# A change to a kernel

A Trainium2 kernel in raw Bass. Each change is traced through the code before it is run; then its result is given, and at the end why.

## The inputs

From the reference program:

~~~python
kernel_name = 'mk_prb_d1_jaxref_r8_ec2a3d'
~~~

The reference program's inputs, by name, type and shape:

~~~text
L0_attn_x: float32 [32, 256, 128]
L0_attn_w_down_q: float32 [64, 128]
L0_attn_w_down_kv: float32 [64, 128]
L0_attn_w_up_q: float32 [1024, 64]
L0_attn_w_up_k: float32 [1024, 64]
L0_attn_w_up_v: float32 [1024, 64]
L0_attn_w_out: float32 [128, 1024]
L0_attn_ln_scale: float32 [128]
L0_attn_ln_bias: float32 [128]
L0_ffn_W_fc: float32 [512, 128]
L0_ffn_W_proj: float32 [128, 512]
~~~

## The kernel

This version passes the check below. Parts that the changes do not touch are left out, as marked.

~~~python
from contextlib import ExitStack
import numpy as np
import concourse.bass as bass
from concourse import mybir
F32 = mybir.dt.float32
F32R = mybir.dt.float32r
ALU = mybir.AluOpType
ACT = mybir.ActivationFunctionType
AXIS_X = mybir.AxisListType.X
B, S, D = 32, 256, 128
H, DH, L = 16, 64, 64
F = 512
P = 128
TT = S // P
PAIRS = H // 2
STEPS = B * PAIRS
UNROLL = 2
BODY = UNROLL * PAIRS
FC = F // P
LN_EPS = 1e-5
BETA, THRESHOLD, NUM_STEPS = 0.9, 1.0, 5
LEAD = {"project": 12, "rope": 10, "scores": 8, "turn": 7, "multiply": 0}
FIRST = -LEAD["project"]
CHUNKS = PAIRS // 2
GROUP = 4
Q = P // 32
HEAD = 8
def done(n):
    return n + 1 + HEAD
def outside(n, end):
    return isinstance(n, int) and not 0 <= n < end
def spike_levels():
    f = np.float32
    def count(y):
        mem, fired, n = f(0), f(0), 0
        for _ in range(NUM_STEPS):
            mem = f(f(f(BETA) * mem) + y) - fired * f(THRESHOLD)
            fired = f(mem > f(THRESHOLD))
            n += int(fired)
        return n
    levels = []
    for k in range(NUM_STEPS):
        low, high = np.array([0.0, 4.0], f).view(np.int32)
        while high - low > 1:
            mid = np.int32((int(low) + int(high)) // 2)
            low, high = (mid, high) if count(mid.view(f)) <= k else (low, mid)
        levels.append(float(np.int32(low).view(f)))
    return levels
def build(nc, x, wup, wdown, wkv_t, wv, wo_t, ln_cols, wfc_t, wproj_t, rope, ident, sel, out):
    ctx = ExitStack()
    with ctx:
        def sb(name, shape, dt=F32):
            return ctx.enter_context(nc.sbuf_tensor(name, shape, dt))
        def pb(name, shape):
            return ctx.enter_context(nc.psum_tensor(name, shape, F32))
        def sem(name):
            return ctx.enter_context(nc.semaphore(name))
# ... lines 58 to 68 left out
        wvo_sb = sb("wvo_sb", [P, PAIRS, D])
# ... lines 70 to 74 left out
        ident_sb = sb("ident_sb", [P, P])
# ... lines 76 to 87 left out
        latent = sb("latent", [P, 2, 2, S], F32R)
        ckv = sb("ckv", [P, 2, TT, L])
        relu_sb = sb("relu_sb", [P, FC, S])
        count = sb("count", [P, 2, S])
        acc_t = sb("acc_t", [P, S])
        resid = sb("resid", [P, 2, TT * D])
        out_sb = sb("out_sb", [P, 2, TT, D])
        raw = sb("raw", [P, 2, 2, 2, S])
        partner = sb("partner", [P, 2, 2, 2, S])
# ... lines 97 to 99 left out
        rden = sb("rden", [P, TT, H])
        rden_hl = sb("rden_hl", [P, TT, P], F32R)
        rden_t = sb("rden_t", [P, S], F32R)
        sel_sb = sb("sel_sb", [P, PAIRS, P], F32R)
        prob = sb("prob", [P, 2, Q, 2, 2, TT, 32])
        u_raw = sb("u_raw", [P, PAIRS, S])
        u_n = sb("u_n", [P, PAIRS, S])
        ps_qk = pb("ps_qk", [P, 2, S])
        ps_s = pb("ps_s", [P, 2, 2, TT, S])
        ps_u = pb("ps_u", [P, 2, S])
        ps_a = pb("ps_a", [P, 512])
        ps_b = pb("ps_b", [P, 512])
        levels = spike_levels()
        w_first, w_later = sem("w_first"), sem("w_later")
        x_loaded = [sem(f"x_loaded{i}") for i in range(2)]
        stored = [sem(f"stored{i}") for i in range(2)]
# ... lines 116 to 125 left out
        rden_ready, rden_hi, rden_split = sem("rden_ready"), sem("rden_hi"), sem("rden_split")
        rt_ready, rt_evac = sem("rt_ready"), sem("rt_evac")
        bc_ready, u_norm = sem("bc_ready"), sem("u_norm")
        out_part = sem("out_part")
        acc_ready, fin_ready = sem("acc_ready"), sem("fin_ready")
        turn_done = sem("turn_done")
        moved = [sem(f"moved{i}") for i in range(2)]
        copied = [sem(f"copied{i}") for i in range(2)]
        u_ready = sem("u_ready")
        u_evac = sem("u_evac")
        stats_ready, moments_ready = sem("stats_ready"), sem("moments_ready")
        eps_ready, rstd_ready, shift_ready = sem("eps_ready"), sem("rstd_ready"), sem("shift_ready")
# ... lines 138 to 146 left out
        final_done = sem("final_done")
        LIF_OPS = NUM_STEPS
# ... lines 149 to 158 left out
        def start_counters(eng, who):
            for s in by_engine[who]:
                eng.sem_inc(s, HEAD)
# ... lines 162 to 170 left out
        FIRST_LOADED, LATER_LOADED = 16 * len(first_loads), 16 * len(later_loads)
# ... lines 172 to 174 left out
        def run(eng, prologue, step):
            prologue()
            for s in range(BODY + FIRST, BODY):
                step(-1, s)
            for s in range(BODY):
                step(0, s)
            with eng.Fori(1, B // UNROLL - 1) as i:
                for s in range(BODY):
                    step(i, s)
            for s in range(BODY):
                step(B // UNROLL - 1, s)
            for s in range(PAIRS):
                step(B // UNROLL, s)
        @block.sync
        def _(sp):
            def load_x(n, par):
                sp.dma_start(x_sb[:, par, :, :], x_v[n]).then_inc(x_loaded[par], 16)
            def store(b, par):
                sp.wait_ge(final_done, done(b))
                sp.dma_start(out_v[b], out_sb[:, par, :, :]).then_inc(stored[par], 16)
            def move(g, s):
                par = (s // GROUP) % 2
                sp.wait_ge(turn_done, done(g))
                sp.sem_inc(sp_waited, 1)
                sp.wait_ge(u_ready, done(g - 2 * GROUP))
                for rows in range(Q):
                    for block_of in range(Q):
                        sp.dma_start(gathered[32 * block_of:32 * block_of + 32, par, rows, :, :, :, :, :],
                                     turned[32 * rows:32 * rows + 32, par, block_of, :, :]).then_inc(moved[par], 16)
            def keep_residual(par):
                sp.dma_start(resid[:, par, :], xn_sb[:, par, :, :].rearrange("p t d -> p (t d)"))\
                    .then_inc(copied[par], 16)
            def prologue():
                load_x(0, 0)
                for dst, src in first_loads:
                    sp.dma_start(dst, src).then_inc(w_first, 16)
                load_x(1, 1)
                for dst, src in later_loads:
                    sp.dma_start(dst, src).then_inc(w_later, 16)
            def step(i, s):
                g, b0, p = i * BODY + s, s // PAIRS, s % PAIRS
                b, turn = i * UNROLL + b0, LEAD["turn"]
                if p == 0:
                    if not outside(b, B):
                        sp.wait_ge(res_ready, done(b))
                    if not outside(b, B) and not outside(b + 2, B):
                        load_x(b + 2, b0)
                    if not outside(b - 2, B):
                        store(b - 2, b0)
                    if not outside(b, B):
                        keep_residual(b0)
                if (s + turn) % GROUP == GROUP - 1 and not outside(g + turn, STEPS):
                    move(g + turn, s + turn)
            run(sp, prologue, step)
            store(B - 1, (B - 1) % 2)
            for par in range(2):
                sp.wait_ge(stored[par], 16 * (B // 2) + 16)
        @block.tensor
        def _(pe):
            def project(g, s, i):
                if s % PAIRS == 0:
                    pe.wait_ge(latent_split, done(i * UNROLL + s // PAIRS))
                pe.wait_ge(raw_ready, done(g - 1))
                cols = slice((s % PAIRS) * P, (s % PAIRS + 1) * P)
                for which in range(2):
                    bank, rhs = ps_qk[:, which, :], latent[:, (s // PAIRS) % 2, which, :]
                    nc.tensor.matmul(bank, wup_hi[:, which, cols], rhs, start=True, stop=False)
                    last = nc.tensor.matmul(bank, wup_lo[:, which, cols], rhs, start=False, stop=True)
                last.then_inc(up_ready, 1)
            def scores(g, s):
                pe.wait_ge(rope_done, done(g))
                pe.wait_ge(exp_done, done(g - 2))
                for t in range(TT):
                    for h in range(2):
                        rows = slice(h * DH, (h + 1) * DH)
                        last = nc.tensor.matmul(ps_s[:, s % 2, h, t, :], qk[rows, s % 4, 0, t * P:(t + 1) * P],
                                                qk[rows, s % 4, 1, :], start=True, stop=True)
                last.then_inc(s_ready, 1)
            def weigh_latents(g, s, i):
                if isinstance(g, int) and g == 0:
                    pe.wait_ge(setup_dve, 4)
                if s % GROUP == 0:
                    pe.wait_ge(moved[(s // GROUP) % 2], (i * (BODY // GROUP // 2) + s // GROUP // 2 + 1) * 16 * Q * Q)
                pe.wait_ge(u_evac, done(g - 1))
                if s % PAIRS == 6:
                    pe.wait_ge(rt_evac, done(i * UNROLL + s // PAIRS))
                elif s % PAIRS == 7 and not outside(i * UNROLL + s // PAIRS - 1, B):
                    pe.wait_ge(final_done, done(i * UNROLL + s // PAIRS - 1))
                if s % PAIRS == 0:
                    pe.wait_ge(ckv_ready, done(i * UNROLL + s // PAIRS))
                for kt in range(TT):
                    for h in range(2):
                        last = nc.tensor.matmul(
                            ps_u[h * L:(h + 1) * L, 0, :], ckv[:, (s // PAIRS) % 2, kt, :],
                            gathered[:, (s // GROUP) % 2, :, s % GROUP, h, kt, :, :].rearrange("p i t r -> p t i r"),
                            start=(kt == 0), stop=(kt == TT - 1))
                last.then_inc(u_ready, 1)
            def transpose_inputs(n, par):
                pe.wait_ge(xn_ready, done(n))
                pe.wait_ge(z_ready, done(n))
                pe.wait_ge(ckv_ready, done(n - 1))
                for src, at in ((z_sb[:, :, :], 0), (xn_sb[:, par, :, :], S)):
                    for t in range(TT):
                        last = nc.tensor.transpose(ps_a[:, at + t * P:at + (t + 1) * P], src[:, t, :], ident_sb[:, :])
                last.then_inc(tr_ready, 1)
            def latents(n):
                pe.wait_ge(tr_evac, done(n))
                nc.tensor.matmul(ps_a[:, 0:S], wdown_sb[:, :], h_t[:, :], start=True, stop=True).then_inc(cc_ready, 1)
            def latents_by_token(n):
                pe.wait_ge(latent_split, done(n))
                pe.wait_ge(relu_done, done(2 * (n - 1) + 1))
                for t in range(TT):
                    last = nc.tensor.matmul(ps_a[:, t * L:(t + 1) * L], h_t[:, t * P:(t + 1) * P], wkv_sb[:, :],
                                            start=True, stop=True)
                last.then_inc(ckv_mm, 1)
            def ffn_in(n, half, par):
                if isinstance(n, int) and n == 0:
                    pe.wait_ge(w_later, LATER_LOADED)
                if half == 0:
                    pe.wait_ge(lif, done((n - 1) * LIF_OPS + LIF_OPS - 1))
                    if not outside(n + 1, B):
                        pe.wait_ge(latent_split, done(n + 1))
                else:
                    pe.wait_ge(relu_done, done(2 * n))
                for j in range(2):
                    c = 2 * half + j
                    last = nc.tensor.matmul(ps_a[:, j * S:(j + 1) * S], wfc_sb[:, c * P:(c + 1) * P], xn_t[:, par, :],
                                            start=True, stop=True)
                last.then_inc(fc_ready, 1)
            def ffn_out(n, half):
                if half == 0:
                    if not outside(n + 2, B):
                        pe.wait_ge(latent_split, done(n + 2))
                    elif not outside(n + 1, B):
                        pe.wait_ge(ckv_ready, done(n + 1))
                pe.wait_ge(sq_done, done(2 * n + half))
                for j in range(2):
                    c = 2 * half + j
                    last = nc.tensor.matmul(ps_a[:, 0:S], wproj_sb[:, c, :], relu_sb[:, c, :],
                                            start=(c == 0), stop=(c == FC - 1))
                if half == 1:
                    last.then_inc(y_ready, 1)
            def transpose_rden(b):
                pe.wait_ge(rden_split, done(b))
                pe.wait_ge(u_evac, done(PAIRS * b + 5))
                for t in range(TT):
                    last = nc.tensor.transpose(ps_u[:, 1, t * P:(t + 1) * P], rden_hl[:, t, :].bitcast(F32), ident_sb[:, :])
                last.then_inc(rt_ready, 1)
            def broadcast_rden(b, c):
                pe.wait_ge(rt_evac, done(b))
                if c == 0:
                    pe.wait_ge(acc_ready, done(b - 1))
                else:
                    pe.wait_ge(u_norm, done(CHUNKS * b + c - 1))
                for j in range(2):
                    last = nc.tensor.matmul(ps_b[:, j * S:(j + 1) * S], sel_sb[:, 2 * c + j, :], rden_t[:, :],
                                            start=True, stop=True)
                last.then_inc(bc_ready, 1)
            def attention_out(b, c):
                if c == 0:
                    pe.wait_ge(u_norm, done(CHUNKS * b + CHUNKS - 1))
                for pair in (2 * c, 2 * c + 1):
                    last = nc.tensor.matmul(ps_b[:, 0:S], wvo_sb[:, pair, :], u_n[:, pair, :],
                                            start=(pair == 0), stop=(pair == PAIRS - 1))
                last.then_inc(out_part, 1)
            def transpose_sum(b):
                pe.wait_ge(acc_ready, done(b))
                if not outside(b + 1, B):
                    pe.wait_ge(u_evac, done(PAIRS * (b + 1) + PAIRS - 2))
                else:
                    pe.wait_ge(u_evac, done(STEPS - 1))
                for t in range(TT):
                    last = nc.tensor.transpose(ps_u[:, 0, t * D:(t + 1) * D], acc_t[:, t * P:(t + 1) * P], ident_sb[:, :])
                last.then_inc(fin_ready, 1)
            def value_by_output():
                pe.wait_ge(w_later, LATER_LOADED)
                for half in range(2):
                    for j in range(PAIRS // 2):
                        pair = half * PAIRS // 2 + j
                        for h in range(2):
                            rows = slice(h * DH, (h + 1) * DH)
                            last = nc.tensor.matmul((ps_u[:, :, :].rearrange("p j s -> p (j s)"), ps_b)[half][h * L:(h + 1) * L, j * D:(j + 1) * D],
                                                    wv_sb[rows, pair, :], wo_sb[rows, pair, :],
                                                    start=True, stop=True)
                last.then_inc(setup_pe, 1)
            def extras(b, b0, p):
                if not outside(b - 1, B):
                    if p < 3:
                        broadcast_rden(b - 1, p + 1)
                    elif p < 7:
                        attention_out(b - 1, p - 3)
                if p == 7:
                    if not outside(b, B):
                        broadcast_rden(b, 0)
                    if not outside(b - 1, B):
                        transpose_sum(b - 1)
                    if not outside(b + 1, B):
                        ffn_in(b + 1, 0, 1 - b0)
                if not outside(b, B):
                    if p == 0:
                        ffn_in(b, 1, b0)
                    elif p in (4, 5):
                        ffn_out(b, p - 4)
                    elif p == 6:
                        transpose_rden(b)
                if p == 1 and not outside(b + 1, B):
                    latents_by_token(b + 1)
                if not outside(b + 2, B):
                    if p == 2:
                        transpose_inputs(b + 2, b0)
                    elif p == 3:
                        latents(b + 2)
                if p == 3 and isinstance(b, int) and b == -1:
                    value_by_output()
            def prologue():
                start_counters(pe, "pe")
                pe.wait_ge(w_first, FIRST_LOADED)
                transpose_inputs(0, 0)
                latents(0)
            def step(i, s):
                g, b0, p = i * BODY + s, s // PAIRS, s % PAIRS
                b = i * UNROLL + b0
                if not outside(g + LEAD["scores"], STEPS):
                    scores(g + LEAD["scores"], s + LEAD["scores"])
                extras(b, b0, p)
                if not outside(g + LEAD["project"], STEPS):
                    project(g + LEAD["project"], s + LEAD["project"], i)
                if not outside(g, STEPS):
                    weigh_latents(g, s, i)
            run(pe, prologue, step)
        @block.scalar
        def _(act):
            def exponentials(g, s, i):
                act.wait_ge(max_ready, done(g))
                act.wait_ge(turn_done, done(g - 2))
                bpar, pair = (s // PAIRS) % 2, s % PAIRS
                if pair == 0:
                    act.wait_ge(rden_ready, done(i * UNROLL + s // PAIRS - 2))
                for h in range(2):
                    for t in range(TT):
                        last = nc.scalar.activation(
                            prob[:, s % 2, :, h, :, t, :].rearrange("p j k c -> p k j c"),
                            ps_s[:, s % 2, h, t, :].rearrange("p (k j c) -> p k j c", k=2, j=Q), ACT.Exp,
                            bias=neg_max[:, s % 2, h, t:t + 1],
                            accum_out=den[:, bpar, t, 2 * pair + h:2 * pair + h + 1])
                last.then_inc(exp_done, 1)
            def copy_projected(g, s, i):
                duo = s // 2
                act.wait_ge(cos_ready, done(g))
                if s % 2 == 0 and not outside(g - 4, STEPS):
                    act.wait_ge(swapped[duo % 2], (i * (BODY // 4) + duo // 2) * 32)
                nc.scalar.copy(raw[:, duo % 2, s % 2, :, :], ps_qk[:, :, :]).then_inc(raw_ready, 1)
            def exchange(g, s):
                duo = s // 2
                act.wait_ge(rope_done, done(g - 4))
                act.sem_inc(act_waited, 1)
                act.wait_ge(raw_ready, done(g))
                for odd in range(2):
                    act.dma_start(partner[1 - odd::2, duo % 2, :, :, :], raw[odd::2, duo % 2, :, :, :])\
                        .then_inc(swapped[duo % 2], 16)
            def copy_u(g, s, i):
                act.wait_ge(u_ready, done(g))
                b, pair = i * UNROLL + s // PAIRS, s % PAIRS
                if pair % 2 == 0 and not outside(b - 1, B):
                    act.wait_ge(u_norm, done(CHUNKS * (b - 1) + pair // 2))
                nc.scalar.copy(u_raw[:, pair, :], ps_u[:, 0, :]).then_inc(u_evac, 1)
            def normalise(n, par, which, i):
                act.wait_ge(shift_ready, done(n))
                if which == 0:
                    if not outside(n - 2, B):
                        act.wait_ge(copied[par], 16 * i)
                    dst, ready = xn_sb[:, par, :, :], xn_ready
                else:
                    act.wait_ge(tr_ready, done(n - 1))
                    dst, ready = z_sb[:, :, :], z_ready
                for t in range(TT):
                    last = nc.scalar.activation(dst[:, t, :], x_sb[:, par, t, :], ACT.Identity,
                                                bias=shift[:, which, t:t + 1], scale=rstd[:, which, t:t + 1])
                last.then_inc(ready, 1)
            def copy_inputs(n, par):
                act.wait_ge(tr_ready, done(n))
                act.wait_ge(w_first, FIRST_LOADED)
                nc.scalar.activation(h_t[:, :], ps_a[:, 0:S], ACT.Identity, bias=ln_sb[:, 1:2], scale=ln_sb[:, 0:1])
                nc.scalar.copy(xn_t[:, par, :], ps_a[:, S:2 * S]).then_inc(tr_evac, 1)
            def lead_latents(n, par):
                act.wait_ge(cc_ready, done(n))
                for which in range(2):
                    rows = slice(which * L, (which + 1) * L)
                    last = nc.scalar.copy(latent[rows, par, which, :], ps_a[rows, 0:S])
                last.then_inc(latent_hi, 1)
            def copy_latents(n, par):
                act.wait_ge(ckv_mm, done(n))
                nc.scalar.copy(ckv[:, par, :, :], ps_a[:, 0:TT * L].rearrange("p (t l) -> p t l", t=TT))\
                    .then_inc(ckv_ready, 1)
            def relu(n, half):
                act.wait_ge(fc_ready, done(2 * n + half))
                nc.scalar.activation(relu_sb[:, 2 * half:2 * half + 2, :],
                                     ps_a[:, :].rearrange("p (c s) -> p c s", c=2), ACT.Relu).then_inc(relu_done, 1)
            def copy_rden(b):
                act.wait_ge(rt_ready, done(b))
                if not outside(b - 1, B):
                    act.wait_ge(bc_ready, done(CHUNKS * (b - 1) + CHUNKS - 1))
                nc.scalar.copy(rden_t[:, :], ps_u[:, 1, :]).then_inc(rt_evac, 1)
            def prologue():
                start_counters(act, "act")
                for which in range(2):
                    normalise(0, 0, which, 0)
                copy_inputs(0, 0)
                lead_latents(0, 0)
            def step(i, s):
                g, b0, p = i * BODY + s, s // PAIRS, s % PAIRS
                b = i * UNROLL + b0
                if not outside(g + LEAD["scores"], STEPS):
                    exponentials(g + LEAD["scores"], s + LEAD["scores"], i)
                if not outside(b, B):
                    if p == 0:
                        relu(b, 1)
                    elif p == 6:
                        copy_rden(b)
                if not outside(b + 1, B):
                    if p == 1:
                        copy_latents(b + 1, 1 - b0)
                    elif p == 7:
                        relu(b + 1, 0)
                if not outside(b + 2, B):
                    if p == 1:
                        normalise(b + 2, b0, 0, i + 1)
                        normalise(b + 2, b0, 1, i + 1)
                    elif p == 2:
                        copy_inputs(b + 2, b0)
                    elif p == 3:
                        lead_latents(b + 2, b0)
                if not outside(g + LEAD["project"], STEPS):
                    copy_projected(g + LEAD["project"], s + LEAD["project"], i)
                if not outside(g, STEPS):
                    copy_u(g, s, i)
                if (s + LEAD["project"]) % 2 == 1 and not outside(g + LEAD["project"], STEPS):
                    exchange(g + LEAD["project"], s + LEAD["project"])
            run(act, prologue, step)
        @block.vector
        def _(dve):
            def rotate(g, s):
                dve.wait_ge(up_ready, done(g))
                dve.wait_ge(s_ready, done(g - 4))
                nc.vector.tensor_tensor(qk[:, s % 4, :, :], ps_qk[:, :, :], cos_sb, ALU.mult).then_inc(cos_ready, 1)
            def row_max(g, s):
                dve.wait_ge(s_ready, done(g))
                dve.wait_ge(exp_done, done(g - 2))
                nc.vector.tensor_reduce(neg_max[:, s % 2, :, :], ps_s[:, s % 2, :, :, :], AXIS_X, ALU.max,
                                        negate=True).then_inc(max_ready, 1)
            def turn(g, s, i):
                par = (s // GROUP) % 2
                dve.wait_ge(exp_done, done(g))
                if s % GROUP == 0 and not outside(g - 2 * GROUP, STEPS):
                    dve.wait_ge(moved[par], (i * (BODY // GROUP // 2) + s // GROUP // 2) * 16 * Q * Q)
                    dve.sem_inc(dve_waited, 1)
                nc.vector.transpose(turned[:, par, :, s % GROUP, :],
                                    prob[:, s % 2, :, :, :, :, :].rearrange("p j h k t c -> p j (h k t c)"))\
                    .then_inc(turn_done, 1)
            def invert_sums(b, b0):
                dve.wait_ge(exp_done, done(PAIRS * b + PAIRS - 1))
                dve.wait_ge(rden_split, done(b - 1))
                nc.vector.reciprocal(rden[:, :, :], den[:, b0, :, :]).then_inc(rden_ready, 1)
            def normalise_u(b, c):
                dve.wait_ge(bc_ready, done(CHUNKS * b + c))
                dve.wait_ge(u_evac, done(PAIRS * b + 2 * c + 1))
                if not outside(b - 1, B):
                    dve.wait_ge(out_part, done(CHUNKS * (b - 1) + c))
                nc.vector.tensor_tensor(u_n[:, 2 * c:2 * c + 2, :], u_raw[:, 2 * c:2 * c + 2, :],
                                        ps_b[:, :].rearrange("p (j s) -> p j s", j=2), ALU.mult).then_inc(u_norm, 1)
            def moments_of(n, par, i):
                dve.wait_ge(x_loaded[par], 16 * (i + 1))
                for t in range(TT):
                    last = nc.vector.bn_stats(stats[:, t, :], x_sb[:, par, t, :])
                last.then_inc(stats_ready, 1)
                dve.wait_ge(stats_ready, done(n))
                dve.wait_ge(shift_ready, done(n - 1))
                dve.sem_inc(dve_waited, 1)
                for t in range(TT):
                    last = nc.vector.bn_aggr(moments[:, t, :], stats[:, t, :])
                last.then_inc(moments_ready, 1)
            def split_latents(n, par):
                dve.wait_ge(latent_hi, done(n))
                for which in range(2):
                    rows, other = slice(which * L, (which + 1) * L), slice((1 - which) * L, (2 - which) * L)
                    last = nc.vector.tensor_tensor(latent[other, par, which, :], ps_a[rows, 0:S],
                                                   latent[rows, par, which, :].bitcast(F32), ALU.subtract)
                last.then_inc(latent_split, 1)
            def integrate(b, par, k):
                if k == 0:
                    dve.wait_ge(y_ready, done(b))
                    dve.wait_ge(acc_ready, done(b - 2))
                    ins = nc.vector.tensor_scalar(count[:, par, :], ps_a[:, 0:S], levels[0], None, ALU.is_gt)
                else:
                    dve.wait_ge(lif, done(b * LIF_OPS + k - 1))
                    ins = nc.vector.scalar_tensor_tensor(count[:, par, :], ps_a[:, 0:S], levels[k],
                                                         count[:, par, :], ALU.is_gt, ALU.add)
                ins.then_inc(lif, 1)
            def add_spikes(b, par):
                dve.wait_ge(out_part, done(CHUNKS * b + CHUNKS - 1))
                dve.wait_ge(lif, done(b * LIF_OPS + LIF_OPS - 1))
                dve.wait_ge(fin_ready, done(b - 1))
                nc.vector.scalar_tensor_tensor(acc_t[:, :], count[:, par, :], 1.0 / NUM_STEPS, ps_b[:, 0:S],
                                               ALU.mult, ALU.add).then_inc(acc_ready, 1)
            def finish(b, par, i):
                dve.wait_ge(fin_ready, done(b))
                dve.wait_ge(copied[par], 16 * (i + 1))
                dve.sem_inc(dve_waited, 1)
                dve.wait_ge(stored[par], 16 * (i + 1))
                nc.vector.tensor_tensor(out_sb[:, par, :, :].rearrange("p t d -> p (t d)"), ps_u[:, 0, :],
                                        resid[:, par, :], ALU.add).then_inc(final_done, 1)
            def prologue():
                start_counters(dve, "dve")
                for par in range(2):
                    dve.sem_inc(stored[par], 16)
                moments_of(0, 0, 0)
                dve.wait_ge(w_first, FIRST_LOADED)
                nc.vector.tensor_copy(wup_hi[:, :, :], wup_raw).then_inc(setup_dve, 1)
                dve.wait_ge(setup_dve, 1)
                nc.vector.tensor_tensor(wup_lo[:, :, :], wup_raw, wup_hi[:, :, :].bitcast(F32),
                                        ALU.subtract).then_inc(setup_dve, 1)
                split_latents(0, 0)
                nc.vector.memset(rden_hl[:, :, :].bitcast(F32), 0.0)
            def copy_value_by_output():
                dve.wait_ge(setup_pe, 1)
                nc.vector.tensor_copy(sel_sb[:, :, :], sel_raw).then_inc(setup_dve, 1)
                nc.vector.tensor_copy(wvo_sb[:, 0:PAIRS // 2, :], ps_u[:, :, :].rearrange("p j s -> p (j s)").rearrange("p (j d) -> p j d", d=D))
                nc.vector.tensor_copy(wvo_sb[:, PAIRS // 2:PAIRS, :],
                                      ps_b[:, :].rearrange("p (j d) -> p j d", d=D)).then_inc(setup_dve, 1)
            def step(i, s):
                g, b0, p = i * BODY + s, s // PAIRS, s % PAIRS
                b = i * UNROLL + b0
                if p == 7 and not outside(b - 1, B):
                    add_spikes(b - 1, 1 - b0)
                if not outside(g + LEAD["scores"], STEPS):
                    row_max(g + LEAD["scores"], s + LEAD["scores"])
                if p == 1 and not outside(b, B):
                    invert_sums(b, b0)
                if not outside(g + LEAD["turn"], STEPS):
                    turn(g + LEAD["turn"], s + LEAD["turn"], i)
                if p == 7 and not outside(b - 1, B):
                    finish(b - 1, 1 - b0, i - 1 + b0)
                if not outside(g + LEAD["project"], STEPS):
                    rotate(g + LEAD["project"], s + LEAD["project"])
                if p < 3 and not outside(b - 1, B):
                    normalise_u(b - 1, p + 1)
                if not outside(b + 2, B):
                    if p == 0:
                        moments_of(b + 2, b0, i + 1)
                    elif p == 3:
                        split_latents(b + 2, b0)
                if p == 3 and isinstance(b, int) and b == -1:
                    copy_value_by_output()
                if not outside(b, B):
                    if p == 5:
                        for k in (0, 1):
                            integrate(b, b0, k)
                    elif p == 6:
                        for k in (2, 3, 4):
                            integrate(b, b0, k)
                    elif p == 7:
                        normalise_u(b, 0)
            run(dve, prologue, step)
        @block.gpsimd
        def _(pool):
            def add_rotated(g, s, i):
                duo = s // 2
                pool.wait_ge(swapped[duo % 2], (i * (BODY // 4) + duo // 2 + 1) * 32)
                other = partner[:, duo % 2, s % 2, :, :]
                nc.gpsimd.tensor_tensor(other, other, sin_sb, ALU.mult).then_inc(sin_ready, 1)
                pool.wait_ge(sin_ready, done(g))
                pool.wait_ge(cos_ready, done(g))
                nc.gpsimd.tensor_tensor(qk[:, s % 4, :, :], qk[:, s % 4, :, :], other, ALU.add).then_inc(rope_done, 1)
            def inverse_std(n):
                pool.wait_ge(moments_ready, done(n))
                pool.wait_ge(shift_ready, done(n - 1))
                pool.sem_inc(pool_waited, 1)
                nc.gpsimd.tensor_scalar(var_eps[:, 0, :], moments[:, :, 1], LN_EPS, None, ALU.add)
                nc.gpsimd.tensor_scalar(var_eps[:, 1, :], moments[:, :, 1], 1.0 + LN_EPS, LN_EPS * LN_EPS,
                                        ALU.mult, ALU.add)
                nc.gpsimd.tensor_scalar(neg_mean[:, :], moments[:, :, 0], -1.0, None, ALU.mult).then_inc(eps_ready, 1)
                pool.wait_ge(eps_ready, done(n))
                pool.wait_ge(z_ready, done(n - 1))
                nc.gpsimd.tensor_tensor(rstd[:, :, :], var_eps[:, :, :], minus_half[:, :, :], ALU.pow)\
                    .then_inc(rstd_ready, 1)
                pool.wait_ge(rstd_ready, done(n))
                nc.gpsimd.tensor_tensor(shift[:, :, :], rstd[:, :, :],
                                        neg_mean[:, :].unsqueeze(1).to_broadcast([P, 2, TT]), ALU.mult)\
                    .then_inc(shift_ready, 1)
            def residual(n, par):
                pool.wait_ge(tr_ready, done(n))
                both = xn_sb[:, par, :, :]
                nc.gpsimd.tensor_tensor(both, x_sb[:, par, :, :], both, ALU.add).then_inc(res_ready, 1)
            def split_sums(b):
                pool.wait_ge(rden_ready, done(b))
                pool.wait_ge(rt_ready, done(b - 1))
                pool.sem_inc(pool_waited, 1)
                high = rden_hl[:, :, 0:H]
                nc.gpsimd.tensor_copy(high, rden[:, :, :]).then_inc(rden_hi, 1)
                pool.wait_ge(rden_hi, done(b))
                nc.gpsimd.tensor_tensor(rden_hl[:, :, H:2 * H], rden[:, :, :], high.bitcast(F32), ALU.subtract)\
                    .then_inc(rden_split, 1)
            def square(n, half):
                pool.wait_ge(relu_done, done(2 * n + half))
                c = slice(2 * half, 2 * half + 2)
                nc.gpsimd.tensor_tensor(relu_sb[:, c, :], relu_sb[:, c, :], relu_sb[:, c, :], ALU.mult)\
                    .then_inc(sq_done, 1)
            def prologue():
                start_counters(pool, "pool")
                nc.gpsimd.memset(minus_half[:, :, :], -0.5).then_inc(setup_pool, 1)
                pool.wait_ge(setup_pool, 1)
                inverse_std(0)
                residual(0, 0)
            def step(i, s):
                g, b0, p = i * BODY + s, s // PAIRS, s % PAIRS
                b = i * UNROLL + b0
                if p == 1 and not outside(b + 2, B):
                    inverse_std(b + 2)
                if not outside(g + LEAD["rope"], STEPS):
                    add_rotated(g + LEAD["rope"], s + LEAD["rope"], i)
                if p < 2 and not outside(b, B):
                    square(b, p)
                if p == 2 and not outside(b, B):
                    split_sums(b)
                if p == 3 and not outside(b + 2, B):
                    residual(b + 2, b0)
            run(pool, prologue, step)
def rope_tables():
    base = 10000.0
    inv_freq = 1.0 / base ** (np.arange(0, DH, 2, dtype=np.float32) / DH)
    freqs = np.outer(np.arange(S, dtype=np.float32), inv_freq)
    cos = np.concatenate([np.cos(freqs), np.cos(freqs)], -1)[:, ::2]
    sin = np.concatenate([np.sin(freqs), np.sin(freqs)], -1)[:, ::2]
    d = np.arange(P) % DH
    sign = np.where(d % 2 == 0, -1.0, 1.0).astype(np.float32)[:, None]
    one = np.stack([cos[:, d // 2].T, sin[:, d // 2].T * sign], 1).astype(np.float32)
    scale = np.float32(1.0 / np.sqrt(DH))
    return np.ascontiguousarray(np.stack([one * scale, one], 2))
def head_selectors():
    sel = np.zeros((P, PAIRS, P), np.float32)
    for pair in range(PAIRS):
        for h in range(2):
            for part in range(2):
                sel[part * H + 2 * pair + h, pair, h * L:(h + 1) * L] = 1.0
    return sel
def kernel(**inputs):
# ... lines 721 to 740 left out
    for name, v in arrays.items():
        v = np.ascontiguousarray(v)
        ins[f"in_{name}"] = v
        args.append(nc.dram_tensor(f"in_{name}", v.shape, mybir.dt.from_np(v.dtype), kind="ExternalInput").ap())
    args.append(nc.dram_tensor("out", (B, S, D), F32, kind="ExternalOutput").ap())
# ... lines 746 to 749 left out
~~~

## The check

Each version is built for the chip and then run in the instruction-level simulator with its race detector on. The run must end, and the outputs must be finite and agree with the reference within bounds. A version can fail by a data race, a semaphore race, a deadlock, NaN or inf, wrong values, a read of memory that it has not written, or a refusal by the build. The simulator fills memory that was never written with NaN and refuses most reads of bytes that still belong to an earlier tile.

## Change 1, to the kernel above

~~~diff
--- before.py
+++ after.py
@@ -106,7 +106,7 @@
         u_n = sb("u_n", [P, PAIRS, S])
         ps_qk = pb("ps_qk", [P, 2, S])
         ps_s = pb("ps_s", [P, 2, 2, TT, S])
-        ps_u = pb("ps_u", [P, 2, S])
+        ps_u = pb("ps_u", [P, 512])
         ps_a = pb("ps_a", [P, 512])
         ps_b = pb("ps_b", [P, 512])
         levels = spike_levels()
@@ -256,16 +256,12 @@
                 if s % GROUP == 0:
                     pe.wait_ge(moved[(s // GROUP) % 2], (i * (BODY // GROUP // 2) + s // GROUP // 2 + 1) * 16 * Q * Q)
                 pe.wait_ge(u_evac, done(g - 1))
-                if s % PAIRS == 6:
-                    pe.wait_ge(rt_evac, done(i * UNROLL + s // PAIRS))
-                elif s % PAIRS == 7 and not outside(i * UNROLL + s // PAIRS - 1, B):
-                    pe.wait_ge(final_done, done(i * UNROLL + s // PAIRS - 1))
                 if s % PAIRS == 0:
                     pe.wait_ge(ckv_ready, done(i * UNROLL + s // PAIRS))
                 for kt in range(TT):
                     for h in range(2):
                         last = nc.tensor.matmul(
-                            ps_u[h * L:(h + 1) * L, 0, :], ckv[:, (s // PAIRS) % 2, kt, :],
+                            ps_u[h * L:(h + 1) * L, 0:S], ckv[:, (s // PAIRS) % 2, kt, :],
                             gathered[:, (s // GROUP) % 2, :, s % GROUP, h, kt, :, :].rearrange("p i t r -> p t i r"),
                             start=(kt == 0), stop=(kt == TT - 1))
                 last.then_inc(u_ready, 1)
@@ -316,15 +312,13 @@
                     last.then_inc(y_ready, 1)
             def transpose_rden(b):
                 pe.wait_ge(rden_split, done(b))
-                pe.wait_ge(u_evac, done(PAIRS * b + 5))
+                pe.wait_ge(acc_ready, done(b - 1))
                 for t in range(TT):
-                    last = nc.tensor.transpose(ps_u[:, 1, t * P:(t + 1) * P], rden_hl[:, t, :].bitcast(F32), ident_sb[:, :])
+                    last = nc.tensor.transpose(ps_b[:, S + t * P:S + (t + 1) * P], rden_hl[:, t, :].bitcast(F32), ident_sb[:, :])
                 last.then_inc(rt_ready, 1)
             def broadcast_rden(b, c):
                 pe.wait_ge(rt_evac, done(b))
-                if c == 0:
-                    pe.wait_ge(acc_ready, done(b - 1))
-                else:
+                if c > 0:
                     pe.wait_ge(u_norm, done(CHUNKS * b + c - 1))
                 for j in range(2):
                     last = nc.tensor.matmul(ps_b[:, j * S:(j + 1) * S], sel_sb[:, 2 * c + j, :], rden_t[:, :],
@@ -339,12 +333,8 @@
                 last.then_inc(out_part, 1)
             def transpose_sum(b):
                 pe.wait_ge(acc_ready, done(b))
-                if not outside(b + 1, B):
-                    pe.wait_ge(u_evac, done(PAIRS * (b + 1) + PAIRS - 2))
-                else:
-                    pe.wait_ge(u_evac, done(STEPS - 1))
                 for t in range(TT):
-                    last = nc.tensor.transpose(ps_u[:, 0, t * D:(t + 1) * D], acc_t[:, t * P:(t + 1) * P], ident_sb[:, :])
+                    last = nc.tensor.transpose(ps_b[:, t * D:(t + 1) * D], acc_t[:, t * P:(t + 1) * P], ident_sb[:, :])
                 last.then_inc(fin_ready, 1)
             def value_by_output():
                 pe.wait_ge(w_later, LATER_LOADED)
@@ -353,21 +343,24 @@
                         pair = half * PAIRS // 2 + j
                         for h in range(2):
                             rows = slice(h * DH, (h + 1) * DH)
-                            last = nc.tensor.matmul((ps_u[:, :, :].rearrange("p j s -> p (j s)"), ps_b)[half][h * L:(h + 1) * L, j * D:(j + 1) * D],
+                            last = nc.tensor.matmul((ps_u, ps_b)[half][h * L:(h + 1) * L, j * D:(j + 1) * D],
                                                     wv_sb[rows, pair, :], wo_sb[rows, pair, :],
                                                     start=True, stop=True)
                 last.then_inc(setup_pe, 1)
             def extras(b, b0, p):
                 if not outside(b - 1, B):
-                    if p < 3:
-                        broadcast_rden(b - 1, p + 1)
-                    elif p < 7:
-                        attention_out(b - 1, p - 3)
+                    if p < 4:
+                        broadcast_rden(b - 1, p)
+                    elif p < 6:
+                        attention_out(b - 1, p - 4)
+                    elif p == 6:
+                        attention_out(b - 1, 2)
+                        attention_out(b - 1, 3)
+                    elif p == 7:
+                        transpose_sum(b - 1)
                 if p == 7:
                     if not outside(b, B):
-                        broadcast_rden(b, 0)
-                    if not outside(b - 1, B):
-                        transpose_sum(b - 1)
+                        transpose_rden(b)
                     if not outside(b + 1, B):
                         ffn_in(b + 1, 0, 1 - b0)
                 if not outside(b, B):
@@ -375,8 +368,6 @@
                         ffn_in(b, 1, b0)
                     elif p in (4, 5):
                         ffn_out(b, p - 4)
-                    elif p == 6:
-                        transpose_rden(b)
                 if p == 1 and not outside(b + 1, B):
                     latents_by_token(b + 1)
                 if not outside(b + 2, B):
@@ -396,9 +387,9 @@
                 b = i * UNROLL + b0
                 if not outside(g + LEAD["scores"], STEPS):
                     scores(g + LEAD["scores"], s + LEAD["scores"])
-                extras(b, b0, p)
                 if not outside(g + LEAD["project"], STEPS):
                     project(g + LEAD["project"], s + LEAD["project"], i)
+                extras(b, b0, p)
                 if not outside(g, STEPS):
                     weigh_latents(g, s, i)
             run(pe, prologue, step)
@@ -437,7 +428,7 @@
                 b, pair = i * UNROLL + s // PAIRS, s % PAIRS
                 if pair % 2 == 0 and not outside(b - 1, B):
                     act.wait_ge(u_norm, done(CHUNKS * (b - 1) + pair // 2))
-                nc.scalar.copy(u_raw[:, pair, :], ps_u[:, 0, :]).then_inc(u_evac, 1)
+                nc.scalar.copy(u_raw[:, pair, :], ps_u[:, 0:S]).then_inc(u_evac, 1)
             def normalise(n, par, which, i):
                 act.wait_ge(shift_ready, done(n))
                 if which == 0:
@@ -472,9 +463,10 @@
                                      ps_a[:, :].rearrange("p (c s) -> p c s", c=2), ACT.Relu).then_inc(relu_done, 1)
             def copy_rden(b):
                 act.wait_ge(rt_ready, done(b))
+                act.wait_ge(final_done, done(b - 1))
                 if not outside(b - 1, B):
                     act.wait_ge(bc_ready, done(CHUNKS * (b - 1) + CHUNKS - 1))
-                nc.scalar.copy(rden_t[:, :], ps_u[:, 1, :]).then_inc(rt_evac, 1)
+                nc.scalar.copy(rden_t[:, :], ps_b[:, S:2 * S]).then_inc(rt_evac, 1)
             def prologue():
                 start_counters(act, "act")
                 for which in range(2):
@@ -484,13 +476,16 @@
             def step(i, s):
                 g, b0, p = i * BODY + s, s // PAIRS, s % PAIRS
                 b = i * UNROLL + b0
+                if p == 0 and not outside(b - 1, B):
+                    copy_rden(b - 1)
                 if not outside(g + LEAD["scores"], STEPS):
                     exponentials(g + LEAD["scores"], s + LEAD["scores"], i)
-                if not outside(b, B):
-                    if p == 0:
-                        relu(b, 1)
-                    elif p == 6:
-                        copy_rden(b)
+                if not outside(g + LEAD["project"], STEPS):
+                    copy_projected(g + LEAD["project"], s + LEAD["project"], i)
+                if (s + LEAD["project"]) % 2 == 1 and not outside(g + LEAD["project"], STEPS):
+                    exchange(g + LEAD["project"], s + LEAD["project"])
+                if p == 0 and not outside(b, B):
+                    relu(b, 1)
                 if not outside(b + 1, B):
                     if p == 1:
                         copy_latents(b + 1, 1 - b0)
@@ -504,12 +499,8 @@
                         copy_inputs(b + 2, b0)
                     elif p == 3:
                         lead_latents(b + 2, b0)
-                if not outside(g + LEAD["project"], STEPS):
-                    copy_projected(g + LEAD["project"], s + LEAD["project"], i)
                 if not outside(g, STEPS):
                     copy_u(g, s, i)
-                if (s + LEAD["project"]) % 2 == 1 and not outside(g + LEAD["project"], STEPS):
-                    exchange(g + LEAD["project"], s + LEAD["project"])
             run(act, prologue, step)
         @block.vector
         def _(dve):
@@ -578,10 +569,12 @@
                                                ALU.mult, ALU.add).then_inc(acc_ready, 1)
             def finish(b, par, i):
                 dve.wait_ge(fin_ready, done(b))
+                if not outside(b + 1, B):
+                    dve.wait_ge(rt_ready, done(b + 1))
                 dve.wait_ge(copied[par], 16 * (i + 1))
                 dve.sem_inc(dve_waited, 1)
                 dve.wait_ge(stored[par], 16 * (i + 1))
-                nc.vector.tensor_tensor(out_sb[:, par, :, :].rearrange("p t d -> p (t d)"), ps_u[:, 0, :],
+                nc.vector.tensor_tensor(out_sb[:, par, :, :].rearrange("p t d -> p (t d)"), ps_b[:, 0:TT * D],
                                         resid[:, par, :], ALU.add).then_inc(final_done, 1)
             def prologue():
                 start_counters(dve, "dve")
@@ -598,7 +591,7 @@
             def copy_value_by_output():
                 dve.wait_ge(setup_pe, 1)
                 nc.vector.tensor_copy(sel_sb[:, :, :], sel_raw).then_inc(setup_dve, 1)
-                nc.vector.tensor_copy(wvo_sb[:, 0:PAIRS // 2, :], ps_u[:, :, :].rearrange("p j s -> p (j s)").rearrange("p (j d) -> p j d", d=D))
+                nc.vector.tensor_copy(wvo_sb[:, 0:PAIRS // 2, :], ps_u[:, :].rearrange("p (j d) -> p j d", d=D))
                 nc.vector.tensor_copy(wvo_sb[:, PAIRS // 2:PAIRS, :],
                                       ps_b[:, :].rearrange("p (j d) -> p j d", d=D)).then_inc(setup_dve, 1)
             def step(i, s):
@@ -608,23 +601,22 @@
                     add_spikes(b - 1, 1 - b0)
                 if not outside(g + LEAD["scores"], STEPS):
                     row_max(g + LEAD["scores"], s + LEAD["scores"])
-                if p == 1 and not outside(b, B):
+                if not outside(g + LEAD["project"], STEPS):
+                    rotate(g + LEAD["project"], s + LEAD["project"])
+                if p < 4 and not outside(b - 1, B):
+                    normalise_u(b - 1, p)
+                if p == 0 and not outside(b + 2, B):
+                    moments_of(b + 2, b0, i + 1)
+                elif p == 3 and not outside(b + 2, B):
+                    split_latents(b + 2, b0)
+                elif p == 4 and not outside(b, B):
                     invert_sums(b, b0)
+                elif p == 7 and not outside(b - 1, B):
+                    finish(b - 1, 1 - b0, i - 1 + b0)
+                if p == 3 and isinstance(b, int) and b == -1:
+                    copy_value_by_output()
                 if not outside(g + LEAD["turn"], STEPS):
                     turn(g + LEAD["turn"], s + LEAD["turn"], i)
-                if p == 7 and not outside(b - 1, B):
-                    finish(b - 1, 1 - b0, i - 1 + b0)
-                if not outside(g + LEAD["project"], STEPS):
-                    rotate(g + LEAD["project"], s + LEAD["project"])
-                if p < 3 and not outside(b - 1, B):
-                    normalise_u(b - 1, p + 1)
-                if not outside(b + 2, B):
-                    if p == 0:
-                        moments_of(b + 2, b0, i + 1)
-                    elif p == 3:
-                        split_latents(b + 2, b0)
-                if p == 3 and isinstance(b, int) and b == -1:
-                    copy_value_by_output()
                 if not outside(b, B):
                     if p == 5:
                         for k in (0, 1):
@@ -632,8 +624,6 @@
                     elif p == 6:
                         for k in (2, 3, 4):
                             integrate(b, b0, k)
-                    elif p == 7:
-                        normalise_u(b, 0)
             run(dve, prologue, step)
         @block.gpsimd
         def _(pool):
@@ -688,16 +678,16 @@
             def step(i, s):
                 g, b0, p = i * BODY + s, s // PAIRS, s % PAIRS
                 b = i * UNROLL + b0
-                if p == 1 and not outside(b + 2, B):
-                    inverse_std(b + 2)
                 if not outside(g + LEAD["rope"], STEPS):
                     add_rotated(g + LEAD["rope"], s + LEAD["rope"], i)
-                if p < 2 and not outside(b, B):
-                    square(b, p)
-                if p == 2 and not outside(b, B):
-                    split_sums(b)
+                if p == 0 and not outside(b + 2, B):
+                    inverse_std(b + 2)
+                if p in (1, 2) and not outside(b, B):
+                    square(b, p - 1)
                 if p == 3 and not outside(b + 2, B):
                     residual(b + 2, b0)
+                if p == 5 and not outside(b, B):
+                    split_sums(b)
             run(pool, prologue, step)
 def rope_tables():
     base = 10000.0
~~~

### Trace

1. Hunks in order.
- `ps_u` becomes `[P, 512]`, the same 2 KiB bank.
- `weigh_latents` loses its waits on `rt_evac` (pair 6) and `final_done` (pair 7), and writes `ps_u[.., 0:S]`.
- `transpose_rden` writes `ps_b[:, S:2S]` and waits on `acc_ready(b-1)` instead of `u_evac`.
- `broadcast_rden` loses `acc_ready` for c = 0.
- `transpose_sum` writes `ps_b[:, 0:S]` and loses its `u_evac` waits.
- `extras`: broadcasts at p 0-3, attention at 4, 5, 6, 6, sum and rden transposes at 7. `project` goes ahead of `extras`.
- ACT: `copy_rden` reads `ps_b`, waits on `final_done(b-1)`, and runs at p 0 of the next batch. `copy_projected` and `exchange` move earlier.
- DVE: `finish` reads `ps_b` and waits on `rt_ready(b+1)`. `invert_sums` runs at p 4, `normalise_u` at p 0-3, `turn` later.
- Pool: `inverse_std` at p 0, squares at p 1 and 2, `split_sums` at p 5.

2. `ps_u`: remaining users are `value_by_output`, its DVE copy, `weigh_latents` and `copy_u`. Each weigh waits `u_evac, done(g - 1)`, and `copy_u` waits `u_ready, done(g)`. The setup use ends before the first weigh by `pe.wait_ge(setup_dve, 4)`: two increments in the prologue, one for `sel_sb`, one for the last `wvo_sb` copy. Both removed waits guarded users that have left this bank.

3. `ps_b` over one batch, b = 5. PE p 0: `broadcast_rden(4,0)`. p 1-3: chunks 1 to 3, each behind `u_norm(CHUNKS*4 + c-1)`. p 4: `attention_out(4,0)` behind `u_norm(19)`, so DVE has finished reading. p 5: chunk 1. p 6: chunks 2 and 3, and the second increment gives `out_part(19)`. No other `ps_b` matmul falls between p 4 and p 6, so no `start=True` clears the bits of the open sum. The Trainium skill's PSUM page says a first matmul clears the whole bank in its quadrants, so this gap is what matters, and it is empty.

4. p 7 of b = 5. DVE first runs `add_spikes(4)`, reading `ps_b[:, 0:S]` after `out_part(19)`. PE's `transpose_sum(4)` waits `acc_ready(4)`, then writes columns 0-255. `transpose_rden(5)` follows on PE and writes columns 256-511. Its bit clearing harms nothing, since the first transpose is complete and data stays.

5. Could DVE read columns 0-255 while PE still writes 256-511, a same-bank conflict? `finish(4)` waits `fin_ready(4)` and then `rt_ready, done(b + 1)`, that is `rt_ready(5)`, set by the last rden transpose. That closes it.

6. Could ACT's `copy_rden(5)` read the bank beside DVE's `finish(4)`? `act.wait_ge(final_done, done(b - 1))` with b = 5 waits for `final_done(4)`. The next PE write, `broadcast_rden(5,0)`, waits `rt_evac(5)`, which carries both reads. The removed `acc_ready(b-1)` is also carried, since `transpose_rden(5)` comes after it on PE. The bank passes PE, DVE, ACT, PE with a wait at each hand-over.

7. First trip: b = 0, p 7: `transpose_sum(-1)` is skipped; `transpose_rden(0)` waits `acc_ready` at done(-1) = 8, the HEAD value. `copy_rden(0)` at b = 1 waits `final_done` at 8 too. The lines that build `by_engine` are left out; existing waits of `done(b)` = b + 9 on both semaphores with one increment per batch show the head is included. Last trip: b = 32 (i = 16), `copy_rden(31)` at p 0, broadcasts and attention p 0-6, `transpose_sum(31)` at p 7. `transpose_rden(32)` is skipped, and `finish(31)` omits the `rt_ready(32)` wait through `outside(32, B)`.

8. Does the p 7 circle deadlock? DVE `finish(b-1)` needs PE's `transpose_rden(b)`, which needs Pool's `split_sums(b)` at p 5, which needs `rden_ready(b)` from DVE at p 4 and `rt_ready(b-1)` from the previous batch. On PE ahead of it are `scores(g+8)`, `project(g+12)` and `transpose_sum`. Scores need rope from Pool at step g-2 and exp from ACT at step g-2; project needs `raw_ready(g+11)` from step g-1. `acc_ready(b-1)` is issued before `finish` on DVE. All point backwards.

9. Boundary p 7 to p 0: `turn(g+7)` stands after `finish`. ACT's `exponentials(g+8)` needs, of the turns, only `turn_done(g+6)`, from the previous step, and ACT's `copy_rden` at p 0 needs `final_done` from the previous step. PE at p 0 does scores and project before `broadcast_rden(b-1,0)`, so DVE's row max and rotate can run. DVE's `normalise_u(b-1,0)` then needs that broadcast and `u_evac(8(b-1)+7)`. No wait refers forward.

10. `project` before `extras`: its first pair of batch b+2 falls at p 4 and waits `latent_split(b+2)`, produced at p 3 by PE `latents`, ACT and DVE. At g = -12 it is `project(0)`, fed by the prologues. SP's `move` at p 0 needs `turn(g+7)` behind `moments_of(b+2)`, but SP issued `load_x(b+2)` earlier in the same step, so it proceeds.

11. Softmax sums. `exponentials` of batch b+1, pair 0 at p 0, waits `rden_ready(b-1)`, done at p 4 of batch b-1, before reusing `den`. `invert_sums(b)` waits for `exp_done(8b+7)` and `rden_split(b-1)`. `split_sums(b)` waits `rt_ready(b-1)` before rewriting `rden_hl`. `rden_t` reuse is guarded by `bc_ready(CHUNKS*(b-1)+3)`.

12. `u_raw` and `u_n`. `copy_u` pair 0 of batch b waits `u_norm(4(b-1))`, now produced by DVE at p 0 of the same batch; that normalise does not depend on this copy. Later pairs 2c come at step 2c, chunk c at step c. `normalise_u(b-1,c)` waits `out_part(4(b-2)+c)`.

13. `ps_a` and ACT reordering. At b = 31, `ffn_out(31,0)` has no latent wait; is `relu(31,1)` finished with `ps_a`? ACT still issues `relu` before `copy_u` at p 0, PE's weigh at p 1 waits that `u_evac`, and the Trainium skill's PSUM page gives ScalarE strict FIFO. `square(b,0)` at p 1 precedes `ffn_out` at p 4, and `sq_done` counts keep order. `inverse_std(b+2)` at p 0 waits `moments_ready` and `z_ready(b+1)`, the latter still guarding `shift` and `rstd`.

14. Legality: `finish` takes one PSUM input (`ps_b`) and `resid` in SBUF; ACT copies 256 columns of PSUM into `rden_t`; transposes write 256 fp32 columns inside one bank. No GpSimd operand is in PSUM.

15. Weighing: no cycle, unguarded reuse or wrong index was found. The riskiest new access is `finish` reading `ps_b` in the bank that `transpose_rden` and `copy_rden` share; `dve.wait_ge(rt_ready, done(b + 1))` and ACT's `final_done` wait close it. The forecast is a pass, with the residual doubt in the unprinted counter lists.

Verdict before the run: it passes the check (chance of passing: 88 in 100).

### Result

The version passed the check. It also gave the right result on a Trainium2 chip.

## Why change 1 passed

A near version failed with a data race:

~~~text
PsumBankConflict: PSUM bank conflict (core 0): DVE READ(ps_b) and the earlier PE WRITE(ps_b) both use PSUM bank 7, partitions 0-31, and nothing orders them: the earlier instruction is PE instruction #348 and engine DVE is only synchronized with PE instructions through #346.
Prior Instruction I-893 :  PE Matmult out=[dt.float32@ps_b_set+384:[[512, 128], [1, 128]]] in=[dt.float32@ident_sb_set:[[128, 128], [1, 128]], dt.float32@rden_hl_set+128:[[256, 128], [1, 128]]] start_tensor_calc=True stop_tensor_calc=True is_transpose=True tile_size=(128, 128) tile_position=(0, 0)  update:S[rt_ready]++1
[cut]
~~~

From that version to this one:

~~~diff
--- before.py
+++ after.py
@@ -570,4 +570,6 @@
             def finish(b, par, i):
                 dve.wait_ge(fin_ready, done(b))
+                if not outside(b + 1, B):
+                    dve.wait_ge(rt_ready, done(b + 1))
                 dve.wait_ge(copied[par], 16 * (i + 1))
                 dve.sem_inc(dve_waited, 1)
~~~

The place most easily broken is the end of a batch in `ps_b`. There `transpose_sum(b - 1)` writes columns 0 to 255, and `transpose_rden(b)`, next in `extras` at `p == 7`, writes columns 256 to 511. Both are the same 2 KiB bank. `finish(b - 1)` reads `ps_b[:, 0:TT * D]`, and its `fin_ready` wait covers only the first writer.

The added `dve.wait_ge(rt_ready, done(b + 1))`, with `finish`'s own `b`, makes DVE wait for the second writer too.

The near version lacked just that wait. Its message names PE #348, a transpose of `rden_hl_set+128` into `ps_b_set+384` (256 + 128, the t = 1 half) that updates `rt_ready`, while DVE was synchronized only through #346. The DVE read is likely `finish`, since the differing lines are in it. #346 is likely the transpose that raises `fin_ready`, two before #348.

The rule is in the message and in the Trainium skill's PSUM page: two engines may not use one bank in the same partitions at once, even at disjoint columns.

After that, `act.wait_ge(final_done, done(b - 1))` keeps ACT's `copy_rden` behind the DVE read, and `broadcast_rden` waits on `rt_evac`. In the kernel before the change the sum and the reciprocals met in `ps_u` instead, where `weigh_latents` carried the `rt_evac` and `final_done` waits.

The trace in hindsight. The forecast was right. Step 5 decided it: it asked about DVE reading columns 0-255 while PE writes 256-511 and closed it with the `rt_ready` wait, the line the near version lacks. Step 6 closed the ACT side.

Step 9 is false in "`u_evac(8(b-1)+7)`". `normalise_u` waits `done(PAIRS * b + 2 * c + 1)`, so for b-1 and c = 0 it is `u_evac(8(b-1)+1)`; +7 belongs to c = 3. The conclusion about cycles is unaffected.

Step 7 rested partly on the left-out `by_engine` lines. The pass settles that doubt for the simulator, and the chip run gave the right result as well.

To carry over. When two PE results are moved into disjoint columns of one PSUM bank, check that a reader on another engine waits for the last PE write issued to that bank before the read, as well as for the write whose data it reads.
